# A change to a kernel

A Trainium2 kernel in raw Bass. Each change is traced through the code before it is run; then its result is given, and at the end why.

## The inputs

From the reference program:

~~~python
kernel_name = 'mk_gnn_preln_d4_gnn_r32_c1ab6c'
~~~

The reference program's inputs, by name, type and shape:

~~~text
x: float32 [3125, 128]
src: int32 [103125]
dst: int32 [103125]
edge_type_8: int32 [103125]
L0_gnn_W_root: float32 [128, 128]
L0_gnn_W_rel: float32 [128, 128]
L0_gnn_b_rel: float32 [128]
L0_gnn_gamma: float32 [128]
L0_gnn_beta: float32 [128]
L1_gnn_W_self0: float32 [128, 128]
L1_gnn_W_neigh0: float32 [128, 128]
L1_gnn_b0: float32 [128]
L1_gnn_W_self1: float32 [128, 128]
L1_gnn_W_neigh1: float32 [128, 128]
L1_gnn_b1: float32 [128]
L2_gnn_W_src: float32 [128, 128]
L2_gnn_b_src: float32 [128]
L2_gnn_W_dst: float32 [128, 128]
L2_gnn_b_dst: float32 [128]
L2_gnn_att: float32 [8, 16]
L2_gnn_bias_out: float32 [128]
L2_gnn_ln_gamma: float32 [128]
L2_gnn_ln_beta: float32 [128]
L3_gnn_w1: float32 [8, 128, 128]
L3_gnn_sl1: float32 [128, 128]
L3_gnn_b1: float32 [128]
L3_gnn_w2: float32 [8, 128, 128]
L3_gnn_sl2: float32 [128, 128]
L3_gnn_b2: float32 [128]
~~~

## The kernel

This version passes the check below. Parts that the changes do not touch are left out, as marked.

~~~python
from contextlib import ExitStack
import concourse.bass as bass
# ... lines 3 to 8 stand in the diff
ENG = mybir.EngineType
P = 128
N = 3125
E = 103125
NT = -(-N // P)
NP = NT * P
LAST = N - (NT - 1) * P
ET = -(-E // P)
U = 13
IT = ET // U
BATCHES = ((0, 3), (3, 7), (7, 10), (10, U))
SPAN = ((0, 7), (7, U))
W = 4096 + P
R = 8
HEADS = 8
# ... lines 24 to 26 left out
EPS = 1e-5
BIG = 1e30
LEAD = 4
# ... lines 30 to 35 stand in the diff
        self.eng, self.sem, self.n = eng, sem, 0
    def after(self, *marks):
        if self.n:
            self.eng.wait_ge(self.sem, self.n)
        for sem, n in marks:
            self.eng.wait_ge(sem, n)
        return self.eng
    def need(self, *marks):
        for sem, n in marks:
            self.eng.wait_ge(sem, n)
        return self.eng
    def did(self, ins):
        ins.then_inc(self.sem, 1)
        self.n += 1
        return (self.sem, self.n)
    def now(self):
        return (self.sem, self.n)
class Dma:
    def __init__(self, sem):
        self.sem, self.n = sem, 0
    def did(self, ins):
        ins.then_inc(self.sem, 16)
        self.n += 16
        return (self.sem, self.n)
    def now(self):
        return (self.sem, self.n)
def build(nc, a, out):
    with ExitStack() as ctx:
        def sem(name):
            return ctx.enter_context(nc.semaphore(name))
        def sb(name, shape, dt=F32):
            return ctx.enter_context(nc.sbuf_tensor(name, shape, dt))
        V = Lane(nc.vector, sem("s_dve"))
        A = Lane(nc.scalar, sem("s_act"))
        T = Lane(nc.tensor, sem("s_pe"))
        G = Lane(nc.gpsimd, sem("s_pool"))
        hot_n, mm_n, add_n = sem("s_onehot"), sem("s_product"), sem("s_added")
        tr_n, trc_n, rl_n, lk_n = sem("s_hotT"), sem("s_hotT_copied"), sem("s_relu"), sem("s_leaky")
        lg_n, lgc_n = sem("s_logits"), sem("s_logits_copied")
        s_row = [sem(f"s_row{k}") for k in range(U)]
        s_odd = [sem(f"s_oddrow{k}") for k in range(U)]
        s_win = [sem(f"s_win{k}") for k in range(U)]
        s_save = [sem(f"s_save{g}") for g in range(len(BATCHES))]
        s_lgout = sem("s_logits_out")
        s_lp = [sem("s_probA"), sem("s_probB")]
        s_xe = [sem("s_rowsA"), sem("s_rowsB")]
        msg_n, pb_n = sem("s_msg"), sem("s_pbc")
        hots_n, summed_n = sem("s_round_hots"), sem("s_tile_summed")
        cnt = {}
# ... lines 85 to 90 left out
        X = sb("X", [P, NT, P])
        H = sb("H", [P, NT, P])
        HT = sb("HT", [P, NP])
# ... lines 94 to 106 stand in the diff
        d0 = sb("d0", [P, ET + U + 1], I32)
        d0row = sb("d0row", [1, IT + 1, 16], I32)
        offrow = sb("offrow", [1, IT + 1, 16], I32)
        iota_i = sb("iota_i", [P, P], I32)
# ... lines 111 to 117 stand in the diff
        bcol = {n: sb("c_" + n, [P, 1]) for n in ("L0_b_rel", "L0_gamma", "L0_beta", "L2_att",
                                                    "L3_b1", "L3_b2")}
        bfull = {n: sb("f_" + n, [P, P]) for n in ("L1_b0", "L1_b1", "L2_bias_out",
                                                   "L2_ln_gamma", "L2_ln_beta")}
        w_sd = sb("w_sd", [P, 2 * P])
        b_sd = sb("b_sd", [P, 2 * P])
        attm = sb("attm", [P, HEADS])
# ... lines 125 to 147 stand in the diff
        lg_e = dram("lg_e", [ET * P, HEADS])
        pr_e = dram("pr_e", [ET * P, HEADS])
        s_in = Dma(sem("s_in"))
# ... lines 151 to 177 stand in the diff
                       (w_sd[:, 0:P], "L2_gnn_W_src"), (w_sd[:, P:2 * P], "L2_gnn_W_dst"),
                       (Wt["L3_sl1"], "L3_gnn_sl1"), (Wt["L3_sl2"], "L3_gnn_sl2")):
            s_par.did(nc.sync.dma_start(dst[:, :], a[k]))
# ... lines 181 to 184 left out
        s_par.did(nc.sync.dma_start(bcol["L2_att"][:, :], a["L2_gnn_att"].rearrange("h (c a) -> (h c) a", a=1)))
        for dst, k in ((bfull["L1_b0"], "L1_gnn_b0"), (bfull["L1_b1"], "L1_gnn_b1"),
                       (b_sd[:, 0:P], "L2_gnn_b_src"), (b_sd[:, P:2 * P], "L2_gnn_b_dst"),
# ... lines 188 to 227 stand in the diff
            for g in range(0, NT, per_bank):
                b = 4 + rot[0] % 4
                rot[0] += 1
# ... lines 231 to 253 left out
        def to(dst, view, func=ACT.Copy):
# ... lines 255 to 262 left out
        def plus_row(dst, row, then=None):
# ... lines 264 to 280 left out
            V.did(V.after().tensor_scalar(st["mean"][:, :], st["sum"][:, :], 1.0 / P, None, ALU.mult))
            m = V.did(V.after().tensor_tensor(dst[:, :, :], src[:, :, :], bc(st["mean"][:, :]), ALU.subtract))
# ... lines 283 to 286 left out
            return V.did(V.after(m).reciprocal(st["rstd"][:, :], st["sd"][:, :]))
        def pre_norm():
            normalise(X, H)
# ... lines 290 to 298 stand in the diff
            return nc.vector.tensor_scalar(hot[:, k, :], iota[:, :], rel[:, bass.ds(col, 1)], None, ALU.is_equal)
# ... lines 300 to 309 stand in the diff
        def add_window(k, i, first, base, mmbase, n):
            nc.vector.wait_ge(mm_n, mmbase + i * U + (k + 1))
            nc.vector.wait_ge(add_n, base + i * U + k)
            av = acc[:, 0:n, bass.ds(first, P)]
            pv = pb[k % 4][:, 0:n * P].rearrange("p (a w) -> p a w", a=n)
# ... lines 315 to 359 stand in the diff
            return (s_row if t % (2 * U) < U else s_odd)[t % U]
        def round_hots(i):
# ... lines 362 to 368 stand in the diff
            return zeros_into_banks(start=True, stop=False)
        def sum_in_banks(table, index, ready):
            hots0, summed0 = cnt[hots_n], cnt[summed_n]
            got0 = {s: cnt[s] for s in (*s_row, *s_odd)}
            def gather_rows_of_tiles():
                nc.gpsimd.wait_ge(*tabled)
                nc.gpsimd.wait_ge(*ready)
                nc.gpsimd.wait_ge(mm_n, cnt[mm_n])
                for t in range(ET):
                    nc.gpsimd.wait_ge(summed_n, summed0 + max(0, t - 2 * U + 1))
                    nc.gpsimd.indirect_dma_start(
                        slot(t), None, table[:, :],
                        bass.IndirectOffsetOnAxis(ap=index[:, t:t + 1], axis=0)).then_inc(slot_sem(t), 16)
            def compare_rounds():
                nc.vector.wait_ge(mm_n, cnt[mm_n])
                nc.vector.wait_ge(summed_n, summed0)
# ... lines 385 to 393 stand in the diff
                    skip_runtime_bounds_check_because="clamped on the chip")[1]
            def add_tiles():
                nc.tensor.wait_ge(*placed)
                place = places(0)
                for i in range(IT):
                    nc.tensor.wait_ge(hots_n, hots0 + i + 1)
                    for k in range(U):
                        t = i * U + k
                        nc.tensor.wait_ge(slot_sem(t), got0[slot_sem(t)] + 16 * (t // (2 * U) + 1))
                        nc.tensor.matmul(sums[:, bass.ds(place[k], P)], slot(t), round_hots(i)[:, k, :],
                                         start=False, stop=False).then_inc(summed_n, 1)
                    if i < IT - 1:
                        place = places(i + 1)
            gather_rows_of_tiles()
            compare_rounds()
            add_tiles()
            closed = zeros_into_banks(start=False, stop=True)
            cnt[hots_n] += IT
            cnt[summed_n] += ET
# ... lines 413 to 429 stand in the diff
                lo = j * STRIDE
                n = STRIDE if j < BANKS - 1 else 512
                nc.tensor.matmul(pb[j][:, 0:n], Wt[w][:, :], HT[:, lo:lo + n], start=False, stop=False)
        def relu_of_banks(dst, bias, done):
            b = bcol[bias][:, 0:1]
            head = dst[:, STRIDE:BANKS * STRIDE].rearrange("p (j c) -> p j c", c=STRIDE)[:, :, 0:P]
            A.did(A.after(done).activation(head, bank[:, 0:BANKS - 1, STRIDE:512], ACT.Identity, bias=b))
            A.did(nc.scalar.activation(dst[:, 0:P], pb[0][:, 0:P], ACT.Relu, bias=b))
            mid = dst[:, 0:(BANKS - 1) * STRIDE].rearrange("p (j c) -> p j c", c=STRIDE)[:, :, P:STRIDE]
            A.did(nc.scalar.activation(mid, bank[:, 0:BANKS - 1, P:STRIDE], ACT.Relu, bias=b))
# ... lines 440 to 452 stand in the diff
            s = slice(c * CH, (c + 1) * CH)
            nc.tensor.matmul(pb[b][:, 0:CH], Wt["L0_rel"][:, :], AT[:, s], start=True, stop=False)
# ... lines 455 to 460 left out
        V.did(V.after().tensor_scalar(bn["mean"][:, :], bn["sum"][:, :], 1.0 / N, None, ALU.mult))
        m = V.did(V.after().tensor_scalar(B1T[:, :], B1T[:, :], bn["mean"][:, 0:1], None, ALU.subtract))
# ... lines 463 to 467 left out
        m = V.did(V.after().tensor_tensor(bn["scale"][:, :], bn["rstd"][:, :], bcol["L0_gamma"][:, :], ALU.mult))
        m = A.did(A.after(m).activation(HT[:, :], B1T[:, :], ACT.Relu, bias=bcol["L0_beta"][:, 0:1],
                                        scale=bn["scale"][:, 0:1]))
# ... lines 471 to 509 stand in the diff
        s_tab.did(nc.sync.dma_start(xs_t.rearrange("(t p) d -> p t d", p=P), both[:, :, 0:P]))
        t2 = s_tab.did(nc.sync.dma_start(xd_t[0:NP, :].rearrange("(t p) d -> p t d", p=P), both[:, :, P:2 * P]))
        for q, s in enumerate((*s_save, s_lgout)):
            lo, hi = q * P // (len(s_save) + 1), (q + 1) * P // (len(s_save) + 1)
            nc.sync.dma_start(xd_t[NP + lo:NP + hi, :], ones[lo:hi, :]).then_inc(s, 16)
            cnt[s] += 16
            nc.sync.wait_ge(s, cnt[s])
        tab = s_tab.now()
# ... lines 518 to 520 left out
        def load_window(k, tile):
            first = nc.sync.value_load(d0[0:1, bass.ds(tile, 1)], min_val=0, max_val=N)
# ... lines 523 to 530 stand in the diff
                load_window(k, k).then_inc(s_win[k], 16)
# ... lines 532 to 537 stand in the diff
        A.after()
        def turn_hot(k):
            nc.tensor.transpose(pb[TB[k]][:, 0:P], hot[:, k, :], ident[:, :]).then_inc(tr_n, 1)
        def copy_hot(k):
            nc.scalar.activation(hotT[:, k, :], pb[TB[k]][:, 0:P], ACT.Copy).then_inc(trc_n, 1)
        for k in (0, 1):
            nc.tensor.wait_ge(hot_n, base[hot_n] + k + 1)
# ... lines 545 to 547 left out
        for t in range(ET):
# ... lines 549 to 552 left out
            nc.gpsimd.indirect_dma_start(
                rows[:, k, :], None, xs_t[:, :],
                bass.IndirectOffsetOnAxis(ap=srcs[:, t:t + 1], axis=0)).then_inc(s_row[k], 16)
        for i in range(IT):
            n0 = i * U
            first = first_nodes(ENG.SP, n0 + U)
# ... lines 559 to 690 left out
        base = dict(cnt)
# ... lines 692 to 740 left out
        done = (add_n, cnt[add_n])
# ... lines 742 to 797 left out
        ready = relation_tables(A.now(), s_par.now())
# ... lines 799 to 802 left out
        done = sum_in_banks(rel_t, relidx, ready)
# ... lines 804 to 809 left out
        ready = relation_tables(m, w2)
        own_into_banks("L3_sl2")
        done = sum_in_banks(rel_t, relidx, ready)
# ... lines 813 to 817 left out
        nc.sync.wait_ge(*V.now())
        s_out = Dma(sem("s_out"))
        s_out.did(nc.sync.dma_start(out[0:(NT - 1) * P, :].rearrange("(t p) d -> p t d", p=P), X[:, 0:NT - 1, :]))
        s_out.did(nc.sync.dma_start(out[(NT - 1) * P:N, :], X[0:LAST, NT - 1, :]))
        nc.sync.wait_ge(*s_out.now())
def kernel(**inputs):
# ... lines 824 to 827 left out
    src, dst, typ = (np.ascontiguousarray(inputs[n]) for n in ("src", "dst", "edge_type_8"))
    src = np.concatenate([src, np.zeros(pad, src.dtype)])
# ... lines 830 to 838 stand in the diff
    for n, v in inputs.items():
        if n not in ("src", "dst", "edge_type_8"):
# ... lines 841 to 849 left out
~~~

## The check

Each version is built for the chip and then run in the instruction-level simulator with its race detector on. The run must end, and the outputs must be finite and agree with the reference within bounds. A version can fail by a data race, a semaphore race, a deadlock, NaN or inf, wrong values, a read of memory that it has not written, or a refusal by the build. The simulator fills memory that was never written with NaN and refuses most reads of bytes that still belong to an earlier tile.

## Change 1, to the kernel above

~~~diff
--- before.py
+++ after.py
@@ -3,6 +3,8 @@
 from concourse import mybir
 F32 = mybir.dt.float32
 I32 = mybir.dt.int32
+F16 = mybir.dt.float16
+B16 = mybir.dt.bfloat16
 ALU = mybir.AluOpType
 ACT = mybir.ActivationFunctionType
 AX = mybir.AxisListType
@@ -30,6 +32,24 @@
 STRIDE = 512 - P
 BANKS = 8
 LASTFIRST = NP - P
+HI = NT
+WD = 4
+CELLS = HI * WD
+KT = 7
+STEPS_OF = 19
+SLOTS = STEPS_OF + 1
+EPOCHS = 84
+STEPS = EPOCHS * STEPS_OF
+QUARTER = STEPS // 4
+GROUP = 4
+WINDOWS = EPOCHS // GROUP
+SPANNED = GROUP * STEPS_OF + 1
+CHUNK = 112
+CHUNKS = 7
+DST = CHUNK * WD
+BLOCKS = CHUNK * CHUNKS
+assert EPOCHS % GROUP == 0 and STEPS % 4 == 0 and STEPS >= ET + BLOCKS - 1 and KT * P >= BLOCKS
+assert BLOCKS * WD >= N and SLOTS % 4 == 0 and SLOTS // 4 * CELLS <= 512
 assert ET % U == 0 and ET * P >= E and CH * 4 <= 2048
 class Lane:
     def __init__(self, eng, sem):
@@ -94,13 +114,6 @@
         B1 = sb("B1", [P, NT, P])
         B1T = B1[:, :, :].rearrange("p t d -> p (t d)")
         invdeg = sb("invdeg", [P, NP])
-        acc = sb("acc", [P, 2, W])
-        buffers = sb("edge_buffers", [P, 4, U, P])
-        rows = buffers[:, 0]
-        hot = buffers[:, 1]
-        win = buffers[:, 2]
-        pbc = buffers[:, 3]
-        hotT = pbc
         srcs = sb("srcs", [P, ET + U], I32)
         relidx = sb("relidx", [P, ET + U], I32)
         rel = sb("rel", [P, ET + U])
@@ -111,7 +124,7 @@
         iota = sb("iota", [P, P])
         ident = sb("ident", [P, P])
         ones = sb("ones", [P, P])
-        zeros = sb("zeros", [P, 512], mybir.dt.bfloat16)
+        zeros = sb("zeros", [P, 512], F16)
         Wt = {n: sb("w_" + n, [P, P]) for n in ("L0_rel", "L0_root", "L1_s0", "L1_n0", "L1_s1", "L1_n1",
                                                 "L3_sl1", "L3_sl2")}
         wrel = sb("wrel", [P, R, P])
@@ -125,23 +138,12 @@
         st = {n: sb("st_" + n, [P, NT]) for n in ("sum", "mean", "var", "sd", "rstd")}
         st["sd8"] = sb("st_rden", [P, NT, HEADS])
         bn = {n: sb("bn_" + n, [P, 1]) for n in ("sum", "mean", "ss", "var", "sd", "rstd", "scale")}
-        rl = sb("rl", [P, 3, P])
-        lk = sb("lk", [P, 3, P])
-        lgs = sb("lgs", [P, U * HEADS])
-        prob = sb("prob", [P, U, HEADS])
-        lg = sb("lg", [P, ET, HEADS])
-        fst = sb("fst", [P, ET])
-        lst = sb("lst", [P, ET])
-        dstr = {n: sb("dstr_" + n, [P, ET], I32) for n in ("own", "prev", "next")}
-        car = sb("car", [P, 2 * HEADS])
-        cs = sb("cs", [HEADS, 4, P])
         sums = ctx.enter_context(nc.psum_tensor("sums", [P, BANKS * 512], F32))
         pb = [sums[:, i * 512:(i + 1) * 512] for i in range(BANKS)]
         bank = sums[:, :].rearrange("p (j c) -> p j c", c=512)
-        stage = [b[:, 0:R, :] for b in (rows, hot, win, pbc)]
         def dram(name, shape):
             return nc.dram_tensor(name, shape, F32, kind="Internal").ap()
-        tabs = [dram(f"tab{i}", [NP, P]) for i in range(3)]
+        adj = dram("adj", [P, (KT * P + SPANNED) * CELLS])
         xs_t, xd_t = dram("xs_t", [NP, P]), dram("xd_t", [W, P])
         rel_t = dram("rel_t", [R * NP, P])
         xs_e = dram("xs_e", [IT, P, U, P])
@@ -151,27 +153,55 @@
         s_x = Dma(sem("s_x"))
         s_par = Dma(sem("s_par"))
         mz = V.did(V.after().memset(X[:, NT - 1, :], 0.0))
-        mz2 = V.did(V.after().memset(srcs[:, ET:ET + U], 0))
+        V.did(V.after().memset(srcs[:, ET:ET + U], 0))
         V.did(V.after().memset(rel[:, ET:ET + U], 0.0))
         V.did(V.after().memset(relidx[:, ET:ET + U], 0))
         d0z = V.did(V.after().memset(d0[:, ET:ET + U + 1], 0))
         V.did(V.after().memset(zeros[:, :], 0.0))
         onz = V.did(V.after().memset(ones[:, :], 1.0))
+        dense = ExitStack()
+        def tmp(stack, name, shape, dt=F32):
+            return stack.enter_context(nc.sbuf_tensor(name, shape, dt))
+        los = tmp(dense, "edge_lo", [P, EPOCHS, STEPS_OF], F16)
+        cells = tmp(dense, "edge_cell", [P, EPOCHS, STEPS_OF], F16)
+        iota_lo = tmp(dense, "iota_lo", [P, P, STEPS_OF], F16)
+        iota_cell = tmp(dense, "iota_cell", [P, CELLS], F16)
+        steprow = tmp(dense, "steprow", [1, EPOCHS, 32], I32)
+        epochrow = tmp(dense, "epochrow", [1, WINDOWS, 16], I32)
+        windowrow = tmp(dense, "windowrow", [1, WINDOWS], I32)
+        early = ExitStack()
+        srow = tmp(early, "src_rows", [P, KT, P], I32)
+        drow = tmp(early, "dst_rows", [P, KT, P], I32)
+        dlast = tmp(early, "dst_last", [P, ET], I32)
+        hi_i = tmp(early, "hi_i", [P, 2, KT, P], I32)
+        digits = tmp(early, "digits", [P, 4, KT, P], B16)
+        below = tmp(early, "tiles_below", [P, KT * ET], B16)
+        past = tmp(early, "blocks_past", [P, KT, STEPS], B16)
+        at_tile = past
+        ones16 = tmp(early, "ones16", [P, P], B16)
+        iota_si = tmp(early, "iota_si", [P, STEPS], I32)
+        iota_s = tmp(early, "iota_s", [P, STEPS])
+        iota_ci = tmp(early, "iota_ci", [P, CELLS], I32)
+        pid_i = tmp(early, "pid_i", [P, KT], I32)
+        pid = tmp(early, "pid", [P, KT])
+        first_d = tmp(early, "block_first", [P, KT])
+        starts = tmp(early, "block_starts", [P, KT])
+        bs = tmp(early, "step_block", [P, STEPS])
+        ts = iota_s
+        rels = iota_si[:, :].bitcast(F32)
+        inside = below[:, 0:2 * STEPS].bitcast(F32)
+        b0 = tmp(early, "epoch_block", [1, EPOCHS])
+        nc.sync.wait_ge(*d0z)
+        s_tabin = Dma(sem("s_tabin"))
+        s_tabin.did(nc.sync.dma_start(dlast[:, :], a["dst_last"].to_broadcast([P, ET])))
+        s_tabin.did(nc.sync.dma_start(srow[:, :, :], a["src_rows"]))
+        s_tabin.did(nc.sync.dma_start(drow[:, :, :], a["dst_rows"]))
         nc.sync.wait_ge(*mz)
         s_x.did(nc.sync.dma_start(X[:, 0:NT - 1, :], a["x"][0:(NT - 1) * P, :].rearrange("(t p) d -> p t d", p=P)))
         s_x.did(nc.sync.dma_start(X[0:LAST, NT - 1, :], a["x"][(NT - 1) * P:N, :]))
-        typ = B1T[:, 0:ET].bitcast(I32)
-        dcol = B1T[:, ET:2 * ET].bitcast(I32)
-        nc.sync.wait_ge(*d0z)
-        s_in.did(nc.sync.dma_start(srcs[:, 0:ET], a["src_col"]))
-        s_in.did(nc.sync.dma_start(typ, a["type_col"]))
-        s_in.did(nc.sync.dma_start(dcol, a["dst_col"]))
-        s_in.did(nc.sync.dma_start(d0[:, 0:ET], a["dst_first"].to_broadcast([P, ET])))
-        for n in ("own", "prev", "next"):
-            s_par.did(nc.sync.dma_start(dstr[n][:, :], a["dst_" + n]))
         raw = {"L1_s0": a["L1_gnn_W_self0"], "L1_n0": a["L1_gnn_W_neigh0"],
                "L1_s1": a["L1_gnn_W_self1"], "L1_n1": a["L1_gnn_W_neigh1"]}
-        wraw = {n: win[:, j, :] for j, n in enumerate(raw)}
+        wraw = {n: invdeg[:, j * P:(j + 1) * P] for j, n in enumerate(raw)}
         for n, src in raw.items():
             s_par.did(nc.sync.dma_start(wraw[n], src))
         for dst, k in ((Wt["L0_rel"], "L0_gnn_W_rel"), (Wt["L0_root"], "L0_gnn_W_root"),
@@ -188,40 +218,119 @@
                        (bfull["L2_bias_out"], "L2_gnn_bias_out"), (bfull["L2_ln_gamma"], "L2_gnn_ln_gamma"),
                        (bfull["L2_ln_beta"], "L2_gnn_ln_beta")):
             s_par.did(nc.sync.dma_start(dst[:, :], a[k].rearrange("(a d) -> a d", a=1).to_broadcast([P, P])))
+        s_in.did(nc.sync.dma_start(srcs[:, 0:ET], a["src_col"]))
+        s_in.did(nc.sync.dma_start(relidx[:, 0:ET], a["type_col"]))
+        s_in.did(nc.sync.dma_start(rel[:, 0:ET].bitcast(I32), a["dst_col"]))
+        s_in.did(nc.sync.dma_start(d0[:, 0:ET], a["dst_first"].to_broadcast([P, ET])))
+        pio = G.did(G.after().iota(pid_i[:, :], pattern=[[P, KT]], base=0, channel_multiplier=1))
+        sio = G.did(G.after().iota(iota_si[:, :], pattern=[[1, STEPS]], base=0, channel_multiplier=0))
+        io = G.did(G.after().iota(iota_i[:, :], pattern=[[1, P]], base=0, channel_multiplier=0))
+        cio = G.did(G.after().iota(iota_ci[:, :], pattern=[[1, CELLS]], base=1, channel_multiplier=0))
         G.did(G.after().memset(ident[:, :], 0.0))
         idn = G.did(G.after().affine_select(out=ident[:, :], in_=ident[:, :], compare_op=ALU.not_equal, fill=1.0,
                                             base=0, pattern=[[-1, P]], channel_multiplier=1))
-        io = G.did(G.after().iota(iota_i[:, :], pattern=[[1, P]], base=0, channel_multiplier=0))
         G.did(G.after().memset(attm[:, :], 1.0))
         G.did(G.after().affine_select(out=attm[:, :], in_=attm[:, :], compare_op=ALU.is_ge, fill=0.0,
                                       base=0, pattern=[[-HD, HEADS]], channel_multiplier=1))
         am = G.did(G.after().affine_select(out=attm[:, :], in_=attm[:, :], compare_op=ALU.is_ge, fill=0.0,
                                            base=HD - 1, pattern=[[HD, HEADS]], channel_multiplier=-1))
-        V.did(V.after(io).tensor_copy(iota[:, :], iota_i[:, :]))
-        V.did(V.after(s_in.now()).scalar_tensor_tensor(out=relidx[:, 0:ET], in0=typ, scalar=float(NP),
-                                                       in1=srcs[:, 0:ET], op0=ALU.mult, op1=ALU.add))
-        V.did(V.after().tensor_scalar(d0[:, 0:ET], d0[:, 0:ET], float(LASTFIRST), None, ALU.min))
-        tabled = V.did(V.after().tensor_tensor(rel[:, 0:ET], dcol, d0[:, 0:ET], ALU.subtract))
-        V.did(V.after().tensor_copy(d0row[0:1, :, 0:U], d0[0:1, 0:ET + U].rearrange("p (i k) -> p i k", k=U)))
-        tabled = V.now()
-        off = B1T[0:1, 2 * ET:3 * ET + U]
-        V.did(V.after().tensor_scalar(off, d0[0:1, 0:ET + U], float(STRIDE), None, ALU.is_ge))
-        for j in range(2, BANKS):
-            V.did(V.after().scalar_tensor_tensor(out=off, in0=d0[0:1, 0:ET + U], scalar=float(j * STRIDE),
-                                                 in1=off, op0=ALU.is_ge, op1=ALU.add))
-        V.did(V.after().scalar_tensor_tensor(out=off, in0=off, scalar=float(P),
-                                             in1=d0[0:1, 0:ET + U], op0=ALU.mult, op1=ALU.add))
-        placed = V.did(V.after().tensor_copy(offrow[0:1, :, 0:U], off.rearrange("p (i k) -> p i k", k=U)))
-        V.did(V.after(am, s_par.now()).tensor_scalar(attm[:, :], attm[:, :], bcol["L2_att"][:, 0:1], None, ALU.mult))
-        V.did(V.after().tensor_tensor(fst[:, :], dstr["own"][:, :], dstr["prev"][:, :], ALU.not_equal))
-        V.did(V.after().tensor_tensor(lst[:, :], dstr["own"][:, :], dstr["next"][:, :], ALU.not_equal))
-        T.need(idn, s_par.now())
+        ios = A.did(A.after(sio).activation(iota_s[:, :], iota_si[:, :], ACT.Copy))
+        iof = A.did(A.after(io).activation(iota[:, :], iota_i[:, :], ACT.Copy))
+        A.did(A.after(cio).activation(iota_cell[:, :], iota_ci[:, :], ACT.Copy))
+        A.did(A.after().activation(iota_lo[:, :, :], iota[:, :].unsqueeze(2).to_broadcast([P, P, STEPS_OF]), ACT.Copy))
+        V.did(V.after(pio).tensor_copy(pid[:, :], pid_i[:, :]))
+        V.did(V.after().tensor_scalar(first_d[:, :], pid[:, :], float(WD), None, ALU.mult))
+        V.did(V.after().memset(ones16[:, :], 1.0))
+        V.after(s_tabin.now())
+        for g in range(KT):
+            m = V.did(nc.vector.tensor_scalar(below[:, g * ET:(g + 1) * ET], dlast[:, :], first_d[:, g:g + 1], None, ALU.is_lt))
+        V.did(V.after().tensor_reduce(starts[:, :], below[:, :].rearrange("p (g t) -> p g t", g=KT), AX.X, ALU.add))
+        V.did(V.after().scalar_tensor_tensor(out=starts[:, :], in0=starts[:, :], scalar=float(ET - 1), in1=pid[:, :],
+                                             op0=ALU.min, op1=ALU.add))
+        V.after(ios)
+        for g in range(KT):
+            m = V.did(nc.vector.tensor_scalar(past[:, g, :], iota_s[:, :], starts[:, g:g + 1], None, ALU.is_ge))
+        T.need(m)
+        for j in range(4):
+            for g in range(KT):
+                counted = nc.tensor.matmul(pb[j][:, 0:QUARTER], ones16[:, :], past[:, g, j * QUARTER:(j + 1) * QUARTER],
+                                           start=(g == 0), stop=(g == KT - 1))
+        counted = T.did(counted)
+        def quarters(t):
+            return t.rearrange("p (j c) -> p j c", c=QUARTER)
+        V.did(V.after().tensor_scalar(hi_i[:, 0], srow[:, :, :], 7, None, ALU.arith_shift_right))
+        hs = V.did(V.after().tensor_scalar(hi_i[:, 1], drow[:, :, :], 7, None, ALU.arith_shift_right))
+        A.did(A.after(hs).activation(digits[:, 1], hi_i[:, 0], ACT.Copy))
+        A.did(A.after().activation(digits[:, 3], hi_i[:, 1], ACT.Copy, scale=float(P)))
+        V.did(V.after().scalar_tensor_tensor(out=digits[:, 0], in0=hi_i[:, 0], scalar=-float(P), in1=srow[:, :, :],
+                                             op0=ALU.mult, op1=ALU.add))
+        dg = V.did(V.after().scalar_tensor_tensor(out=digits[:, 2], in0=hi_i[:, 1], scalar=-float(P), in1=drow[:, :, :],
+                                                  op0=ALU.mult, op1=ALU.add))
+        V.did(V.after(counted).tensor_scalar(quarters(bs[:, :]), bank[:, 0:4, 0:QUARTER], -1.0, None, ALU.add))
+        bsd = V.now()
+        V.did(V.after().tensor_tensor(ts[:, :], iota_s[:, :], bs[:, :], ALU.subtract))
+        V.after()
+        for k in range(KT):
+            m = V.did(nc.vector.tensor_scalar(at_tile[:, k, :], ts[:, :], pid[:, k:k + 1], None, ALU.is_equal))
+        T.need(m, A.now(), dg)
+        for b, terms in ((4, (0,)), (0, (1,))):
+            for j in range(4):
+                for k in range(KT):
+                    m = nc.tensor.matmul(pb[b + j][:, 0:QUARTER], digits[:, terms[0], k, :],
+                                         at_tile[:, k, j * QUARTER:(j + 1) * QUARTER],
+                                         start=(k == 0), stop=(k == KT - 1))
+            looked = T.did(m)
+            if b == 4:
+                lod = A.did(A.after(looked).activation(los[:, :, :].rearrange("p e k -> p (e k)")
+                                                       .rearrange("p (j c) -> p j c", c=QUARTER),
+                                                       bank[:, 4:8, 0:QUARTER], ACT.Copy))
+        T.need(lod)
+        for j in range(4):
+            for k in range(KT):
+                for q in (2, 3):
+                    m = nc.tensor.matmul(pb[4 + j][:, 0:QUARTER], digits[:, q, k, :],
+                                         at_tile[:, k, j * QUARTER:(j + 1) * QUARTER],
+                                         start=(k == 0 and q == 2), stop=(k == KT - 1 and q == 3))
+        dsts = T.did(m)
+        bs0 = bs[0:1, :].rearrange("p (e k) -> p e k", k=STEPS_OF)
+        jr = ts[0:1, :].rearrange("p (e k) -> p e k", k=STEPS_OF)
+        step = steprow[0:1, :, 0:STEPS_OF]
+        V.did(V.after().tensor_copy(b0[:, :], bs0[:, :, 0]))
+        V.did(V.after().tensor_tensor(jr, bs0, b0[:, :].unsqueeze(2).to_broadcast([1, EPOCHS, STEPS_OF]), ALU.subtract))
+        V.did(V.after().tensor_scalar(step, jr, float(SLOTS // 4), None, ALU.is_ge))
+        for q in (2, 3):
+            V.did(V.after().scalar_tensor_tensor(out=step, in0=jr, scalar=float(q * SLOTS // 4), in1=step,
+                                                 op0=ALU.is_ge, op1=ALU.add))
+        V.did(V.after().tensor_scalar(jr, jr, float(CELLS), None, ALU.mult))
+        V.did(V.after().scalar_tensor_tensor(out=step, in0=step, scalar=float(512 - SLOTS // 4 * CELLS), in1=jr,
+                                             op0=ALU.mult, op1=ALU.add))
+        b0w = b0[:, :].rearrange("p (w g) -> p w g", g=GROUP)
+        V.did(V.after().tensor_scalar(b0[:, :], b0[:, :], float(CELLS), None, ALU.mult))
+        V.did(V.after().tensor_copy(windowrow[:, :], b0w[:, :, 0]))
+        V.did(V.after().tensor_tensor(epochrow[0:1, :, 0:GROUP], b0w,
+                                      b0w[:, :, 0:1].to_broadcast([1, WINDOWS, GROUP]), ALU.subtract))
+        carry = steprow[0:1, :, STEPS_OF:STEPS_OF + 1].rearrange("p (w g) k -> p w (g k)", g=GROUP)
+        V.did(V.after().tensor_copy(carry[:, :, 1:GROUP], epochrow[0:1, :, 1:GROUP]))
+        V.did(V.after().memset(carry[:, 0:1, 0:1], 0))
+        stepped = V.did(V.after().tensor_tensor(carry[:, 1:WINDOWS, 0], b0w[:, 1:WINDOWS, 0], b0w[:, 0:WINDOWS - 1, 0],
+                                                ALU.subtract))
+        V.did(V.after(dsts).scalar_tensor_tensor(out=quarters(rels), in0=quarters(bs[:, :]), scalar=-float(WD),
+                                                 in1=bank[:, 4:8, 0:QUARTER], op0=ALU.mult, op1=ALU.add))
+        V.did(V.after().tensor_scalar(inside, rels, 0.0, None, ALU.is_ge))
+        V.did(V.after().scalar_tensor_tensor(out=inside, in0=rels, scalar=float(WD), in1=inside,
+                                             op0=ALU.is_lt, op1=ALU.mult))
+        V.did(V.after(looked).scalar_tensor_tensor(out=quarters(rels), in0=bank[:, 0:4, 0:QUARTER], scalar=float(WD),
+                                                   in1=quarters(rels), op0=ALU.mult, op1=ALU.add))
+        celled = V.did(V.after().scalar_tensor_tensor(out=cells[:, :, :].rearrange("p e k -> p (e k)"), in0=rels,
+                                                      scalar=1.0, in1=inside, op0=ALU.add, op1=ALU.mult))
+        T.need(idn, s_par.now(), celled)
         for j, n in enumerate(raw):
             tw = T.did(nc.tensor.transpose(pb[4][:, j * P:(j + 1) * P], wraw[n], ident[:, :]))
         A.need(tw)
         for j, n in enumerate(raw):
             A.did(nc.scalar.activation(Wt[n][:, :], pb[4][:, j * P:(j + 1) * P], ACT.Copy))
         wt_ready = A.now()
+        V.did(V.after(am, s_par.now()).tensor_scalar(attm[:, :], attm[:, :], bcol["L2_att"][:, 0:1], None, ALU.mult))
         last_evac = {b: wt_ready for b in (4, 5, 6, 7)}
         rot = [0]
         def groups(per_bank=4):
@@ -290,9 +399,6 @@
             return V.did(V.after().scalar_tensor_tensor(out=H[:, :, :], in0=H[:, :, :], scalar=0.0,
                                                         in1=bc(st["rstd"][:, :]), op0=ALU.max, op1=ALU.mult))
         s_tab = Dma(sem("s_tab"))
-        def write_table(tab, src, mark):
-            nc.sync.wait_ge(*mark)
-            return s_tab.did(nc.sync.dma_start(tab.rearrange("(t p) d -> p t d", p=P), src[:, :, :]))
         def batch_of(k):
             return next(b for b, (lo, hi) in enumerate(BATCHES) if lo <= k < hi)
         def one_hot(k, col):
@@ -300,10 +406,6 @@
         def first_hots():
             for k in range(LEAD):
                 one_hot(k, k).then_inc(hot_n, 1)
-        def clear_acc(n):
-            ins = V.after().memset(acc[:, 0:n, 0:NP + P], 0.0)
-            ins.then_inc(add_n, 1)
-            cnt[add_n] += 1
         def first_nodes(eng, tile):
             row = d0row[0:1, tile // U, 0:U]
             return nc.values_load_multi_w_load_instructions(row, engines=(eng,), min_val=0, max_val=N)[1]
@@ -315,45 +417,6 @@
             nc.vector.tensor_tensor(av, av, pv, ALU.add).then_inc(add_n, 1)
         def bank_free(k, i, base):
             nc.tensor.wait_ge(add_n, base + i * U + (k - 3 if k else 0))
-        def gather_rows(table, index):
-            for t in range(ET):
-                k = t % U
-                if t >= U:
-                    nc.gpsimd.wait_ge(mm_n, cnt[mm_n] + t - U + 1)
-                nc.gpsimd.indirect_dma_start(
-                    rows[:, k, :], None, table[:, :],
-                    bass.IndirectOffsetOnAxis(ap=index[:, t:t + 1], axis=0)).then_inc(s_row[k], 16)
-        def edge_sum(table, index, ready, with_degree=False, beside=None):
-            n = 2 if with_degree else 1
-            clear_acc(n)
-            nc.gpsimd.wait_ge(*tabled)
-            nc.gpsimd.wait_ge(*ready)
-            nc.gpsimd.wait_ge(mm_n, cnt[mm_n])
-            gather_rows(table, index)
-            V.after()
-            first_hots()
-            if beside:
-                beside()
-            base = {s: cnt[s] for s in (hot_n, mm_n, add_n, *s_row)}
-            for i in range(IT):
-                first = first_nodes(ENG.DVE, i * U)
-                for k in range(U):
-                    nc.tensor.wait_ge(hot_n, base[hot_n] + i * U + (k + 1))
-                    bank_free(k, i, base[add_n])
-                    nc.tensor.wait_ge(s_row[k], base[s_row[k]] + i * 16 + 16)
-                    m = nc.tensor.matmul(pb[k % 4][:, 0:P], rows[:, k, :], hot[:, k, :], start=True, stop=True)
-                    if with_degree:
-                        m = nc.tensor.matmul(pb[k % 4][:, P:2 * P], ones[:, :], hot[:, k, :], start=True, stop=True)
-                    m.then_inc(mm_n, 1)
-                    one_hot((k + LEAD) % U, i * U + (k + LEAD)).then_inc(hot_n, 1)
-                    add_window(k, i, first[k], base[add_n], base[mm_n], n)
-            cnt[hot_n] += ET + LEAD
-            cnt[mm_n] += ET
-            cnt[add_n] += ET
-            for s in s_row:
-                cnt[s] += 16 * IT
-            V.need((add_n, cnt[add_n]), (hot_n, cnt[hot_n]))
-            return (add_n, cnt[add_n])
         def slot(t):
             return (rows if t % (2 * U) < U else win)[:, t % U, :]
         def slot_sem(t):
@@ -362,7 +425,8 @@
             return (hot, pbc)[i % 2]
         def zeros_into_banks(start, stop):
             for j in range(BANKS):
-                m = nc.tensor.matmul(pb[j], zeros[:, 0:P], zeros[:, :], start=start, stop=stop)
+                w = 1 if stop else 512
+                m = nc.tensor.matmul(pb[j][:, 0:w], zeros[:, 0:P], zeros[:, 0:w], start=start, stop=stop)
             return T.did(m)
         def clear_banks():
             T.need(A.now(), V.now())
@@ -385,9 +449,11 @@
                 for i in range(IT):
                     if i > 1:
                         nc.vector.wait_ge(summed_n, summed0 + (i - 1) * U)
-                    nc.vector.tensor_tensor(round_hots(i)[:, :, :], iota[:, :].unsqueeze(1).to_broadcast([P, U, P]),
-                                            rel[:, i * U:(i + 1) * U].unsqueeze(2).to_broadcast([P, U, P]),
-                                            ALU.is_equal).then_inc(hots_n, 1)
+                    for k in range(U):
+                        t = i * U + k
+                        made = nc.vector.tensor_scalar(round_hots(i)[:, k, :], iota[:, :], rel[:, t:t + 1], None,
+                                                       ALU.is_equal)
+                    made.then_inc(hots_n, 1)
             def places(i):
                 return nc.values_load_multi_w_load_instructions(
                     offrow[0:1, i, 0:U], engines=(ENG.PE,), min_val=0, max_val=BANKS * 512 - P,
@@ -413,17 +479,6 @@
             for s in (*s_row, *s_odd):
                 cnt[s] += 16 * (IT // 2)
             return closed
-        def mean_of_banks(done, j):
-            lo = j * STRIDE
-            w = STRIDE if j < BANKS - 1 else 512
-            av = AT[:, lo:lo + w]
-            m = A.did(A.after(done).activation(av, pb[j][:, 0:w], ACT.Copy))
-            V.after(m)
-            if j:
-                head = AT[:, lo:lo + P]
-                V.did(nc.vector.tensor_tensor(head, head, pb[j - 1][:, STRIDE:512], ALU.add))
-                V.after()
-            return V.did(nc.vector.tensor_tensor(av, av, invdeg[:, lo:lo + w], ALU.mult))
         def own_into_banks(w):
             clear_banks()
             for j in range(BANKS):
@@ -440,13 +495,152 @@
             t = A.did(nc.scalar.activation(dst[:, (BANKS - 1) * STRIDE + P:NP], pb[BANKS - 1][:, P:512], ACT.Relu, bias=b))
             m = V.did(V.after(t).tensor_tensor(head, head, bank[:, 1:BANKS, 0:P], ALU.add))
             return A.did(A.after(m).activation(head, head, ACT.Relu))
-        AT = acc[:, 0, 0:NP]
-        DG = acc[:, 1, 0:NP]
+        early.close()
         V.need(s_x.now())
         h = pre_norm()
-        tab = write_table(tabs[0], H, h)
+        build = ExitStack()
+        filled = [tmp(build, f"adj_window{j}", [P, SPANNED * CELLS]) for j in (0, 1)]
+        hot_lo = [tmp(build, f"hot_lo{j}", [P, P, STEPS_OF], F16) for j in (0, 1)]
+        hot_cell = [tmp(build, f"hot_cell{j}", [P, STEPS_OF, CELLS], F16) for j in (0, 1)]
+        ehot_n, estep_n, ebuilt_n, eout_n = sem("s_epoch_hots"), sem("s_epoch_steps"), sem("s_epoch_built"), sem("s_epoch_out")
+        s_adj = sem("s_adj_stored")
+        def compare_epochs():
+            V.after()
+            for e in range(EPOCHS):
+                if e > 1:
+                    nc.vector.wait_ge(estep_n, e - 1)
+                nc.vector.tensor_tensor(hot_lo[e % 2][:, :, :], iota_lo[:, :, :],
+                                        los[:, e, :].unsqueeze(1).to_broadcast([P, P, STEPS_OF]), ALU.is_equal)
+                nc.vector.tensor_tensor(hot_cell[e % 2][:, :, :],
+                                        iota_cell[:, :].unsqueeze(1).to_broadcast([P, STEPS_OF, CELLS]),
+                                        cells[:, e, :].unsqueeze(2).to_broadcast([P, STEPS_OF, CELLS]),
+                                        ALU.is_equal).then_inc(ehot_n, 1)
+        def count_edges():
+            T.need(stepped, A.now())
+            for e in range(EPOCHS):
+                half = sums[:, (e % 2) * 2048:(e % 2 + 1) * 2048]
+                place = nc.values_load_multi_w_load_instructions(
+                    steprow[0:1, e, 0:SLOTS], engines=(ENG.PE,), min_val=0, max_val=(SPANNED - 1) * CELLS,
+                    skip_runtime_bounds_check_because="made on the chip from counts")[1]
+                place = [nc.s_assert_within(v, 0, 2048 - CELLS, skip_runtime_bounds_check_because="made on the chip")
+                         for v in place[:STEPS_OF]] + [place[STEPS_OF]]
+                if e > 1:
+                    nc.tensor.wait_ge(eout_n, e - 1)
+                for j in range(4):
+                    nc.tensor.matmul(half[:, j * 512:j * 512 + SLOTS // 4 * CELLS], zeros[:, 0:P],
+                                     zeros[:, 0:SLOTS // 4 * CELLS], start=True, stop=False)
+                nc.tensor.wait_ge(ehot_n, e + 1)
+                for k in range(STEPS_OF):
+                    m = nc.tensor.matmul(half[:, bass.ds(place[k], CELLS)], hot_lo[e % 2][:, :, k], hot_cell[e % 2][:, k, :],
+                                         start=False, stop=False)
+                m.then_inc(estep_n, 1)
+                if e:
+                    nc.tensor.wait_ge(eout_n, e)
+                    nc.tensor.matmul(half[:, 0:CELLS], ident[:, :],
+                                     filled[(e - 1) // GROUP % 2][:, bass.ds(place[STEPS_OF], CELLS)],
+                                     start=False, stop=False)
+                for j in range(4):
+                    m = nc.tensor.matmul(half[:, j * 512:j * 512 + 1], zeros[:, 0:P], zeros[:, 0:1], start=False, stop=True)
+                m.then_inc(ebuilt_n, 1)
+        def move_out():
+            A.need(stepped)
+            for w in range(WINDOWS):
+                at = nc.values_load_multi_w_load_instructions(
+                    epochrow[0:1, w, 0:GROUP], engines=(ENG.Activation,), min_val=0,
+                    max_val=(SPANNED - SLOTS) * CELLS, skip_runtime_bounds_check_because="made on the chip from counts")[1]
+                if w > 1:
+                    nc.scalar.wait_ge(s_adj, 16 * (w - 1))
+                for g in range(GROUP):
+                    e = w * GROUP + g
+                    nc.scalar.wait_ge(ebuilt_n, e + 1)
+                    if e:
+                        nc.scalar.wait_ge(eout_n, e)
+                    nc.scalar.activation(
+                        filled[w % 2][:, bass.ds(at[g], SLOTS * CELLS)].rearrange("p (a c) -> p a c", a=4),
+                        bank[:, (e % 2) * 4:(e % 2) * 4 + 4, 0:SLOTS // 4 * CELLS], ACT.Copy).then_inc(eout_n, 1)
+        def store_windows():
+            nc.sync.wait_ge(*stepped)
+            for w in range(WINDOWS):
+                first = nc.sync.value_load(windowrow[0:1, w:w + 1], min_val=0, max_val=KT * P * CELLS)
+                nc.sync.wait_ge(eout_n, GROUP * (w + 1))
+                if w:
+                    nc.sync.wait_ge(s_adj, 16 * w)
+                nc.sync.dma_start(adj[:, bass.ds(first, SPANNED * CELLS)], filled[w % 2][:, :]).then_inc(s_adj, 16)
+        compare_epochs()
+        count_edges()
+        move_out()
+        store_windows()
+        T.need((ebuilt_n, EPOCHS))
+        A.need((eout_n, EPOCHS))
+        V.need((estep_n, EPOCHS), (eout_n, EPOCHS))
+        build.close()
+        dense.close()
+        dense = ExitStack()
+        held = [tmp(dense, f"adj_chunk{j}", [P, CHUNK, HI, WD]) for j in (0, 1)]
+        AT = tmp(dense, "sumsT", [P, NP])
+        dsum = tmp(dense, "degree_parts", [P, CHUNK, WD])
+        s_held = [Dma(sem("s_chunk0")), Dma(sem("s_chunk1"))]
+        nc.sync.wait_ge(s_adj, 16 * WINDOWS)
+        nc.sync.wait_ge(eout_n, EPOCHS)
+        nc.sync.wait_ge(ehot_n, EPOCHS)
+        nc.sync.wait_ge(ebuilt_n, EPOCHS)
+        def load_chunk(c, b, *marks):
+            for mark in marks:
+                nc.sync.wait_ge(*mark)
+            s_held[b].did(nc.sync.dma_start(held[b][:, :, :, :].rearrange("p b h w -> p (b h w)"),
+                                            adj[:, c * CHUNK * CELLS:(c + 1) * CHUNK * CELLS]))
+        def aggregate(order, first, tables, drained, evict, beside=None):
+            for n, c in enumerate(order):
+                b = (first + n) % 2
+                T.need(s_held[b].now(), drained[n % 2])
+                ps = pb[n % 2][:, 0:DST]
+                for hi in range(HI):
+                    m = nc.tensor.matmul(ps.rearrange("p (b w) -> p b w", w=WD), tables[:, hi, :], held[b][:, :, hi, :],
+                                         start=(hi == 0), stop=(hi == HI - 1))
+                m = T.did(m)
+                extra = beside(c, b) if beside else m
+                if n + 2 < len(order):
+                    load_chunk(order[n + 2], b, m, extra)
+                drained[n % 2] = evict(c, ps, m)
+            return drained
+        def dst_of(t, c):
+            return t[:, c * DST:(c + 1) * DST]
+        def keep(c, ps, m):
+            A.need(m)
+            return A.did(nc.scalar.activation(dst_of(AT, c), ps, ACT.Copy))
+        def keep_mean(c, ps, m):
+            V.need(m)
+            return V.did(nc.vector.tensor_tensor(dst_of(AT, c), ps, dst_of(invdeg, c), ALU.mult))
+        def degrees(c, b):
+            V.after(s_held[b].now())
+            m = V.did(nc.vector.tensor_reduce(dsum[:, :, :], held[b][:, :, :, :].rearrange("p b h w -> p b w h"), AX.X, ALU.add))
+            T.need(m, V.now())
+            t = T.did(nc.tensor.matmul(pb[2][:, 0:DST], ones[:, :], dsum[:, :, :].rearrange("p b w -> p (b w)"),
+                                       start=True, stop=True))
+            V.did(V.after(t).tensor_scalar(dst_of(invdeg, c), pb[2][:, 0:DST], 1.0, None, ALU.max))
+            V.did(V.after().reciprocal(dst_of(invdeg, c), dst_of(invdeg, c)))
+            return m
+        load_chunk(0, 0)
+        load_chunk(1, 1)
         turn(lambda t: H[:, t, :], to(HT, cols_of), h)
-        summed = edge_sum(tabs[0], srcs, tab, with_degree=True)
+        V.did(V.after().memset(AT[:, BLOCKS * WD:NP], 0.0))
+        A.need(V.now())
+        drained = aggregate(range(CHUNKS), 0, H, [A.now(), A.now()], keep, degrees)
+        load_chunk(0, 1, T.now(), V.now())
+        summed = A.now()
+        nc.vector.wait_ge(*s_in.now())
+        V.did(V.after().scalar_tensor_tensor(out=relidx[:, 0:ET], in0=relidx[:, 0:ET], scalar=float(NP),
+                                             in1=srcs[:, 0:ET], op0=ALU.mult, op1=ALU.add))
+        V.did(V.after().tensor_scalar(d0[:, 0:ET], d0[:, 0:ET], float(LASTFIRST), None, ALU.min))
+        V.did(V.after().tensor_tensor(rel[:, 0:ET], rel[:, 0:ET].bitcast(I32), d0[:, 0:ET], ALU.subtract))
+        tabled = V.did(V.after().tensor_copy(d0row[0:1, :, 0:U], d0[0:1, 0:ET + U].rearrange("p (i k) -> p i k", k=U)))
+        place, firsts = offrow[0:1, :, 0:U], d0row[0:1, :, 0:U]
+        V.did(V.after().tensor_scalar(place, firsts, float(STRIDE), None, ALU.is_ge))
+        for j in range(2, BANKS):
+            V.did(V.after().scalar_tensor_tensor(out=place, in0=firsts, scalar=float(j * STRIDE),
+                                                 in1=place, op0=ALU.is_ge, op1=ALU.add))
+        placed = V.did(V.after().scalar_tensor_tensor(out=place, in0=place, scalar=float(P),
+                                                      in1=firsts, op0=ALU.mult, op1=ALU.add))
         for c in range(NCH):
             b = 4 + c % 4
             T.need(last_evac[b], A.now(), summed)
@@ -471,39 +665,54 @@
         turn(lambda t: HT[:, t * P:(t + 1) * P], add_to_x, m)
         h = pre_norm()
         A.need(T.now())
-        tab = write_table(tabs[1], H, h)
         turn(lambda t: H[:, t, :], to(HT, cols_of), h)
-        clear_banks()
-        V.did(V.after().tensor_scalar(invdeg[:, :], DG, 1.0, None, ALU.max))
-        V.did(V.after().reciprocal(invdeg[:, :], invdeg[:, :]))
-        done = sum_in_banks(tabs[1], srcs, tab)
-        V.need(tab)
-        for j in range(BANKS):
-            mean = mean_of_banks(done, j)
-        for b in (4, 5, 6, 7):
-            last_evac[b] = mean
+        T.need(h)
+        drained = aggregate((6, 0, 1, 2, 3, 4, 5), 0, H, [A.now(), A.now()], keep_mean)
+        mean = V.now()
+        load_chunk(0, 0, T.now())
         def relu_rows(tiles, m):
             A.did(A.after(m).activation(tiles_of(H, tiles), tiles_of(H, tiles), ACT.Relu))
             return m
         product([(AT, Wt["L1_n0"][:, :]), (HT, Wt["L1_s0"][:, :])], plus_row(H, bfull["L1_b0"], relu_rows), mean)
-        tab = write_table(tabs[2], H, A.now())
         A.need(T.now())
         turn(lambda t: H[:, t, :], to(HT, cols_of), A.now())
-        V.need(T.now())
-        clear_banks()
-        V.did(V.after().tensor_tensor(X[:, :, :], X[:, :, :],
-                                      bfull["L1_b1"][:, :].unsqueeze(1).to_broadcast([P, NT, P]), ALU.add))
-        done = sum_in_banks(tabs[2], srcs, tab)
-        for j in range(BANKS):
-            mean = mean_of_banks(done, j)
-        for b in (4, 5, 6, 7):
-            last_evac[b] = mean
+        V.did(V.after(T.now()).tensor_tensor(X[:, :, :], X[:, :, :],
+                                             bfull["L1_b1"][:, :].unsqueeze(1).to_broadcast([P, NT, P]), ALU.add))
+        T.need(A.now())
+        drained = aggregate((5, 0, 1, 2, 3, 4, 6), 0, H, [A.now(), A.now()], keep_mean)
+        mean = V.now()
         product([(AT, Wt["L1_n1"][:, :]), (HT, Wt["L1_s1"][:, :])], add_to_x, mean)
-        V.need(tab)
         h = pre_norm()
         A.need(T.now())
         turn(lambda t: H[:, t, :], to(HT, cols_of), h)
+        V.need(T.now())
+        dense.close()
+        acc = sb("acc", [P, 2, W])
+        buffers = sb("edge_buffers", [P, 4, U, P])
+        rows = buffers[:, 0]
+        hot = buffers[:, 1]
+        win = buffers[:, 2]
+        pbc = buffers[:, 3]
+        hotT = pbc
+        stage = [b[:, 0:R, :] for b in (rows, hot, win, pbc)]
+        rl = sb("rl", [P, 3, P])
+        lk = sb("lk", [P, 3, P])
+        lgs = sb("lgs", [P, U * HEADS])
+        prob = sb("prob", [P, U, HEADS])
+        lg = sb("lg", [P, ET, HEADS])
+        fst = sb("fst", [P, ET])
+        lst = sb("lst", [P, ET])
+        dstr = {n: sb("dstr_" + n, [P, ET], I32) for n in ("own", "prev", "next")}
+        car = sb("car", [P, 2 * HEADS])
+        cs = sb("cs", [HEADS, 4, P])
+        AT = acc[:, 0, 0:NP]
+        DG = acc[:, 1, 0:NP]
         both = acc[:, :, :].rearrange("p a w -> p (a w)")[:, 0:NT * 2 * P].rearrange("p (t d) -> p t d", d=2 * P)
+        s_dstr = Dma(sem("s_dstr"))
+        nc.sync.wait_ge(*T.now())
+        nc.sync.wait_ge(*V.now())
+        for n in ("own", "prev", "next"):
+            s_dstr.did(nc.sync.dma_start(dstr[n][:, :], a["dst_" + n]))
         V.need(T.now())
         product([(HT, w_sd[:, :])], plus_row(both, b_sd), A.now(), per_bank=2)
         nc.sync.wait_ge(*V.now())
@@ -523,8 +732,6 @@
             return nc.sync.dma_start(win[:, k, :], xd_t[bass.ds(first, P), :])
         nc.gpsimd.wait_ge(*tab)
         nc.sync.wait_ge(*tab)
-        nc.sync.wait_ge(summed_n, cnt[summed_n])
-        nc.gpsimd.wait_ge(summed_n, cnt[summed_n])
         nc.tensor.wait_ge(*A.now())
         with nc.allow_non_contiguous_dma(reason="window rows"):
             for k in range(U):
@@ -532,6 +739,8 @@
                 cnt[s_win[k]] += 16
         V.after()
         first_hots()
+        V.did(V.after(s_dstr.now()).tensor_tensor(fst[:, :], dstr["own"][:, :], dstr["prev"][:, :], ALU.not_equal))
+        V.did(V.after().tensor_tensor(lst[:, :], dstr["own"][:, :], dstr["next"][:, :], ALU.not_equal))
         V.did(V.after(T.now()).tensor_tensor(H[:, :, :], H[:, :, :],
                                              bfull["L2_bias_out"][:, :].unsqueeze(1).to_broadcast([P, NT, P]), ALU.add))
         base = dict(cnt)
@@ -830,9 +1039,13 @@
     typ = np.concatenate([typ, np.zeros(pad, typ.dtype)])
     dst = np.concatenate([dst, np.full(pad, N, dst.dtype)])
     end = np.full(1, -1, dst.dtype)
+    def by_tile(v, fill):
+        return np.concatenate([v, np.full((KT * P - ET) * P, fill, v.dtype)]).reshape(KT, P, P).transpose(1, 0, 2)
     arrays = {
         "src_col": src.reshape(ET, P).T, "type_col": typ.reshape(ET, P).T, "dst_col": dst.reshape(ET, P).T,
-        "dst_first": dst[::P][None, :], "dst_own": dst.reshape(P, ET),
+        "dst_first": dst[::P][None, :], "dst_last": dst[P - 1::P][None, :],
+        "src_rows": by_tile(src, 0), "dst_rows": by_tile(dst, N),
+        "dst_own": dst.reshape(P, ET),
         "dst_prev": np.concatenate([end, dst[:-1]]).reshape(P, ET),
         "dst_next": np.concatenate([dst[1:], end]).reshape(P, ET),
     }
~~~

### Trace

1. Hunks in order.
- Imports add F16 and B16. Constants: STEPS = 1596, QUARTER = 399, CELLS = 100, SLOTS = 20, WINDOWS = 21, SPANNED = 77, DST = 448, BLOCKS = 784.
- `acc`, `buffers`, `rl` through `cs` move to after the dense part. `zeros` becomes F16. `tabs` gives way to DRAM `adj`.
- Scratch stacks `dense` and `early` appear. `wraw` moves into `invdeg`. Inputs load to `srcs`, `relidx`, `rel`, `d0`.
- Index preparation uses PSUM banks 0-7.
- `edge_sum`, `gather_rows`, `write_table` and `mean_of_banks` go. The closing zero matmul narrows to one column. Round hots use `tensor_scalar`.
- Epoch building adds `ehot_n`, `estep_n`, `ebuilt_n`, `eout_n`, `s_adj` and uses all eight banks.
- `aggregate` uses `held`, banks 0 and 1, and bank 2 for degrees.
- Late buffers, `s_dstr` and the host arrays follow.

2. Are the step indices right? `starts` is min(tiles whose last dst < 4b, 805) + b. Block 0 starts at step 0, and block 783 at 805 + 783 = 1588. Steps 1589 to 1595 fall in blocks 784 to 790 with tile 805. Their dst is at most 3125, below 3136, so `inside` is 0. Starts are strictly increasing, so a block number rises by at most one per step.

3. Are the low-precision digits exact? Low digits are at most 127 and high digits at most 24. 24 * 128 = 3072 has few significant bits, so bf16 holds it. Cells reach 100 and F16 holds them. Layouts agree: `pid` is k*128+p, and `by_tile` puts row tile k*128+p on partition p.

4. Do the aliases hold? `at_tile = past` is rewritten after `V.after(counted)`. `rels` overwrites `iota_si` after ACT's read, ordered by `V.after(ios)`. `inside` takes 3192 of the 5642 elements of `below`, whose reduce is past. ACT's `los` copy reads banks 4-7, and `T.need(lod)` precedes the dst matmuls there. The weight transposes into bank 4 wait for `celled`, which follows both PSUM reads.

5. Are epoch places in range? jr = 18 gives 1800 + 3*12 = 1836, inside 2048 - 100. jr = 5 gives 512, a bank start. The carry offset reaches at most 76 * 100 = 7600. `at[3]` reaches 5700, and 5700 + 2000 = 7700 ends the window. Slot 19 is zeroed by the 500-column start matmul, so a carry from it is finite.

6. The store reads all 77 slots of `filled`. Is the tail written? An average epoch advances about nine blocks, so only about 48 slots are filled. The rest lies over `early`, whose first 61600 bytes were mostly written on all partitions. `filled` is 2 * 30800 = 61600 bytes, so the tail holds stale data. Window w+1 overwrites the tail in `adj`, and stores are serialised by `s_adj`. The last window's tail lies beyond block 783. Alignment gaps between tensors cannot be judged from the printed lines, so a small doubt about a read of unwritten bytes remains.

7. Epoch semaphores, first trips. e=0: PE zeroes banks 0-3, waits `ehot_n` 1, does 19 matmuls, `estep_n` 1, `ebuilt_n` 1; ACT copies and makes `eout_n` 1. e=1 uses banks 4-7 and waits `eout_n` 1 before the carry. e=2 waits `eout_n` 1 before reusing banks 0-3. A middle trip, e=42, waits 41 for epoch 40's evacuation of the same half. DVE waits `estep_n` e-1 before rewriting a hot pair. ACT at w>1 waits for store w-2. All of these hold inside the loop.

8. Last trip, e=83. `half` is banks 4-7, as 83 % 2 = 1. PE waits `eout_n` 82 and later 83, so it knows only that epoch 82 is out. It issues the closing zeros and raises `ebuilt_n` to 84. ACT then waits `nc.scalar.wait_ge(ebuilt_n, e + 1)`, that is 84, and only then reads `bank[:, 4:8, 0:500]`, raising `eout_n` to 84.

9. Who makes PE wait for `eout_n` 84 before it writes banks 4-7 again? After the loops the waits are `T.need((ebuilt_n, EPOCHS))`, `A.need((eout_n, EPOCHS))` and `V.need((estep_n, EPOCHS), (eout_n, EPOCHS))`. PE's own wait is on its own increment, so it says nothing about ACT's read. The four `nc.sync.wait_ge` lines bind only the sync queue.

10. The next PE work is `turn(lambda t: H[:, t, :], to(HT, cols_of), h)`. Its bank is `b = 4 + rot[0] % 4`, always one of 4 to 7, just the half that ACT still reads. Mark `h` is the `pre_norm` result, emitted before `compare_epochs`. `last_evac[b]` is `wt_ready`, older still. The body of `turn` is left out.

11. Could its hidden lines close this with a lane mark? ACT's epoch copies increment `eout_n` through `.then_inc`, not `A.did`. `A.now()` therefore names an ACT count reached before `move_out`. `V.now()` likewise predates the epochs, as `V.need` adds no increment. So no lane mark available at that point carries epoch 83's evacuation. The passing kernel's `turn` has no reason to name `eout_n`, which is new.

12. Does timing or engine order close it? ACT starts its read exactly when `ebuilt_n` reaches 84, and PE becomes free to transpose into the bank at the same moment. They are different engines. The Trainium skill's PSUM page says that a TensorE write and a ScalarE read of one bank and quadrant together raise a collision, and that such accesses need a semaphore guard by bank. The first transpose covers all partitions of the bank. Its overwrite can also destroy columns that ACT has yet to copy.

13. Remaining places. `aggregate` banks 0 and 1 were evacuated at epoch 82, known by PE. Degrees use `pb[2]`, and `T.need(m, V.now())` covers the previous V read. `load_chunk` for n+2 waits for both the matmul and the reduce. `held`, `AT` and `dsum` total 104192 bytes, under the late group's 108344, so the peak does not grow there. `dstr` loads wait for T and V before reusing bytes.

14. Weighing. The index arithmetic and epoch ring hold up. The stale tail of `filled` is a minor doubt. The missing PE wait for the last `eout_n` leaves ACT's read of banks 4-7 unordered with the first transposes, on every schedule a detector considers. The forecast is a data race in PSUM.

Verdict before the run: it fails with a data race (chance of passing: 14 in 100).

### Result

The version read memory that it had not written, or went out of bounds.

~~~text
RuntimeError: Attempt to read data for sbuf tensor adj_window0 (id: 82) accessed memory that's potentially conflicting with
  - digits (line 164, 
~~~

## Trying a fix

The message says that a read of `adj_window0` met bytes of the earlier tile `digits`; its id is 82, `digits` stands at line 164, and the rest is cut. The change puts both `filled` windows over the closed `early` tiles. ACT writes only 20 slots from each of four places, while the store reads `SPANNED` = 77, so an average window leaves about 29 unwritten. `srow`, `drow`, `dlast` and `hi_i` take 17560 bytes, then comes `digits`; window 0 spans 30800. A repair must write every slot before ACT's first copy: clearing both windows once keeps the store's fixed shape. Two different faults printed beside it are mended too: PE lacks `eout_n` 84 (step 9), and `load_chunk(0, 0, T.now())` overwrites chunk 5 in buffer 0, although the next order wants 5 there and 0 in buffer 1.

~~~diff
--- before.py
+++ after.py
@@ -503,4 +503,6 @@
         hot_lo = [tmp(build, f"hot_lo{j}", [P, P, STEPS_OF], F16) for j in (0, 1)]
         hot_cell = [tmp(build, f"hot_cell{j}", [P, STEPS_OF, CELLS], F16) for j in (0, 1)]
+        for j in (0, 1):
+            cleared = V.did(V.after().memset(filled[j][:, :], 0.0))
         ehot_n, estep_n, ebuilt_n, eout_n = sem("s_epoch_hots"), sem("s_epoch_steps"), sem("s_epoch_built"), sem("s_epoch_out")
         s_adj = sem("s_adj_stored")
@@ -544,5 +546,5 @@
                 m.then_inc(ebuilt_n, 1)
         def move_out():
-            A.need(stepped)
+            A.need(cleared)
             for w in range(WINDOWS):
                 at = nc.values_load_multi_w_load_instructions(
@@ -571,5 +573,5 @@
         move_out()
         store_windows()
-        T.need((ebuilt_n, EPOCHS))
+        T.need((ebuilt_n, EPOCHS), (eout_n, EPOCHS))
         A.need((eout_n, EPOCHS))
         V.need((estep_n, EPOCHS), (eout_n, EPOCHS))
@@ -670,5 +672,5 @@
         drained = aggregate((6, 0, 1, 2, 3, 4, 5), 0, H, [A.now(), A.now()], keep_mean)
         mean = V.now()
-        load_chunk(0, 0, T.now())
+        load_chunk(0, 1, T.now())
         def relu_rows(tiles, m):
             A.did(A.after(m).activation(tiles_of(H, tiles), tiles_of(H, tiles), ACT.Relu))
~~~

Both windows are fully written before ACT's first copy, and PE and the stores follow ACT through `eout_n`. The memsets follow DVE's waits for the index matmuls, which cover the other readers of `early`. No space or semaphore is added, and PE's new wait for 84 is reachable because ACT needs only `ebuilt_n` 84. Chunk 5 stays in buffer 0. Left-out lines and the late buffers, which the stopped run may not have reached, carry the remaining risk. Chance of passing: 73 in 100.

The patched version passed the check.

The run confirms that the four edits together pass the check (not run on a chip). The memsets cure the refused read for the check: each window slot is written before ACT's first copy, and the change stays whole. They join DVE's queue ahead of `compare_epochs`. The try's sentence that a repair must write every slot before ACT's first copy is too strict: each slot need only be written before the store reads it, so clearing only the slots that a window's copies skip would also do (by the code, not run). No run tested the `eout_n` wait or the `load_chunk` edit alone.

## Why change 1 failed

The check decides the case: most reads may not touch bytes that still belong to an earlier tile, and only a write hands them over. Before the change no window was stored whole from released memory; `acc` was a tile of its own, and `clear_acc` wrote its `NP + P` columns before any sum was added.

The cleared values change no used result. Each tail stored to `adj` is replaced by later windows, serialised on `s_adj`, and the last tail lies past block 783, which no chunk loads. By the code this fault alone would not harm a chip (not run).

Two more rules bear on the other edits, though no run showed either fault. Another engine may write a PSUM region again only when its write is ordered after the last read there, for example by a wait on that reader's increment or through a chain of waits. A prefetch may overwrite only a buffer whose chunk the next pass does not take from it.

On a chip. Only the checker objects to this; by the code and the pages no harm to the result on a chip follows (not run).

The trace in hindsight. Step 6 reached the place: "The rest lies over `early`, whose first 61600 bytes were mostly written". It treated written bytes as readable, whereas the check also refuses bytes of an earlier tile. Its own 48 slots against the 77 read, set beside that sentence, gave the failure. Step 14 then ranked it a minor doubt.

The gap of steps 9 to 12 is a second matter. The patched version closes it with `T.need((ebuilt_n, EPOCHS), (eout_n, EPOCHS))`; no run shows the race.

Step 13 checked the waits of `load_chunk` but not which chunk each buffer holds at the handover. With chunk 5 in `held[0]` and chunk 4 in `held[1]`, the unpatched load would make the order `(5, 0, ...)` take chunk 0 for 5 and chunk 4 for 0, which gives wrong sums (not run).

To carry over. When a tile placed on released memory is filled piecewise at data-dependent offsets but stored whole, compare the bytes written with the bytes read; earlier data in the tail does not make the read legal under this check. When double-buffered chunks carry over between passes, list which chunk each buffer holds at the handover.
